# Batched graph network: attention, edge removal, SAGE, GCN and aggregation layers

A Trainium2 kernel in raw Bass, and a series of changes to it. Each change is traced through the code, then its result is given.

The kernel runs its layers as successive phases, each with its own scope of SBUF tensors, PSUM tensors and semaphores and one program per engine queue. Adjacency blocks are loaded in turn into two buffers, and a buffer is refilled only after a semaphore shows that its last reader is done. In gcn_phase the vector engine also turns the adjacency rows of the first ROW_GRAPHS graphs into bits in `K["rowbits"]`. In maxdeg_phase the rows of the remaining graphs are loaded in chunks, compared into `rowbin`, and multiplied with three bf16 parts of the normalised features. Counting semaphores such as `bits_ready`, `h_ready` and `in_used` order the engines, and drains order dependent instructions on one engine.

## The inputs

The reference program's inputs, by name, type and shape:

~~~text
x: float32 [8, 1024, 128]
adj: float32 [8, 1024, 1024]
nodemask: int32 [8, 1024]
L0_gnn_W_w: float32 [128, 128]
L0_gnn_W_b: float32 [128]
L0_gnn_a_w: float32 [256]
L0_gnn_a_b: float32 []
L1_gnn_Wr1: float32 [128, 128]
L1_gnn_Wx1: float32 [128, 128]
L1_gnn_b1: float32 [128]
L1_gnn_g1: float32 [128]
L1_gnn_be1: float32 [128]
L1_gnn_Wr2: float32 [128, 128]
L1_gnn_Wx2: float32 [128, 128]
L1_gnn_b2: float32 [128]
L1_gnn_g2: float32 [128]
L1_gnn_be2: float32 [128]
L1_gnn_Wr3: float32 [128, 128]
L1_gnn_Wx3: float32 [128, 128]
L1_gnn_b3: float32 [128]
L1_gnn_g3: float32 [128]
L1_gnn_be3: float32 [128]
L1_gnn_Wl: float32 [384, 128]
L1_gnn_bl: float32 [128]
L2_gnn_weight: float32 [128, 128]
L2_gnn_bias: float32 [128]
L3_gnn_U: float32 [128, 128]
~~~

## The kernel

This version passes the check below. Parts that the changes do not touch are left out, as marked.

~~~python
import itertools
from contextlib import ExitStack
import concourse.bass as bass
from concourse import mybir
ALU = mybir.AluOpType
ACT = mybir.ActivationFunctionType
F32 = mybir.dt.float32
BF16 = mybir.dt.bfloat16
F16 = mybir.dt.float16
I32 = mybir.dt.int32
F8 = mybir.dt.float8e5
U16 = mybir.dt.uint16
AX = mybir.AxisListType.X
P = 128
HALF = 512
LN_EPS = 1e-5
BN_EPS = 1e-5
NORM_EPS = 1e-12
DENSE_ROW = 10.0
FAST_ROUNDS = 4
ROUND = float(2 ** 23)
(V_WB, V_B1, V_B2, V_B3, V_BL, V_G1, V_G2, V_G3, V_E1, V_E2, V_E3, V_BIAS2) = range(12)
NVEC = 12
FLAG_MAX = 0x43000000
ROW_GRAPHS = 3
class Shapes:
    def __init__(self, x, adj):
        self.B, self.N, self.D = x.shape
        self.NB = self.N // P
        self.T = self.B * self.NB
        self.NH = self.N // HALF
        self.HB = HALF // P
        assert self.D == P and self.B % 2 == 0 and self.N % HALF == 0
def per_pair(engine, B, body):
    if B > 2:
        with engine.Fori(0, B // 2 - 1) as g:
            for parity in range(2):
                body(g * 2 + parity, parity, False)
    for parity in range(2):
        body(B - 2 + parity, parity, parity == 1)
def block_rows(tensor3, b, nb):
    g = tensor3[b] if isinstance(b, int) else tensor3[bass.ds(b, 1)].rearrange("o m n -> (o m) n")
    return g[nb * P:(nb + 1) * P, :]
def graph(tensor3, b):
# ... lines 45 to 47 left out
def tiles(tensor, b, nb):
    return tensor[:, bass.ds(b * nb, nb)] if not isinstance(b, int) else tensor[:, b * nb:(b + 1) * nb]
def along_features(col, d):
    return col.unsqueeze(2).to_broadcast([P, col.shape[1], d])
def along_tiles(row, t):
    return row.unsqueeze(1).to_broadcast([P, t, row.shape[1]])
def norm_buffers(sb, sem, tag, NB, D, sink=F32):
    return dict(stat=sb(f"{tag}_stat", [P, 6, NB], F32), junk=None if sink is None else sb(f"{tag}_junk", [P, NB, D], sink),
                mean_ready=sem(f"{tag}_mean_ready"), std_ready=sem(f"{tag}_std_ready"), scale_ready=sem(f"{tag}_scale_ready"),
                passed=sem(f"{tag}_passed"))
def norm_mean(nc, dve, x, w):
    s, v = w["stat"], nc.vector
    v.tensor_reduce(s[:, 0, :], x, AX, ALU.add)
    dve.drain()
    v.tensor_scalar(s[:, 1, :], s[:, 0, :], -1.0 / x.shape[2], None, ALU.mult).then_inc(w["mean_ready"], 1)
def norm_scale(nc, dve, w, b):
    s, v = w["stat"], nc.vector
# ... lines 65 to 84 left out
class GraphStream:
    def __init__(self, z, sb, sem, sources):
        self.B, self.NB, self.sources, self.stage = z.B, z.NB, sources, 0
        self.buffers = [sb(f"adjT{i}", [P, z.NB, z.N], F32) for i in range(2)]
        self.loaded = [sem(f"loaded{i}") for i in range(2)]
    def load(self, sp, source, b, par):
        hb = self.NB // 2
        for c in range(2):
            sp.dma_start(self.buffers[par][:, c * hb:(c + 1) * hb, :],
                         graph(source, b)[:, c * hb:(c + 1) * hb, :]).then_inc(self.loaded[par], 16)
    def wait_loaded(self, engine, b, par):
        engine.wait_ge(self.loaded[par], (b - par) * 16 + (32 + self.stage * self.B * 16))
    def sync_program(self, sp, used, issued):
        if self.stage == 0:
            for b in range(2):
                self.load(sp, self.sources[0], b, b)
        def body(b, par, last):
            more = not (isinstance(b, int) and b >= self.B - 2)
            if more or self.stage + 1 < len(self.sources):
                sp.wait_ge(used, b + 1)
                sp.sem_inc(issued, 1)
                self.load(sp, self.sources[self.stage + (0 if more else 1)], b + 2 if more else par, par)
        per_pair(sp, self.B, body)
class Scope:
    def __init__(self, nc, tag):
        self.nc, self.tag, self.stack = nc, tag, ExitStack()
        self.sems = []
# ... lines 112 to 119 left out
    def sb(self, name, shape, dt):
        return self.stack.enter_context(self.nc.sbuf_tensor(f"{self.tag}_{name}", shape, dt))
    def ps(self, name, shape, dt=F32):
        return self.stack.enter_context(self.nc.psum_tensor(f"{self.tag}_{name}", shape, dt))
    def sem(self, name):
        self.sems.append(self.nc.alloc_semaphore(f"{self.tag}_{name}"))
        return self.sems[-1]
# ... lines 127 to 139 left out
def attention_phase(nc, z, A, K):
    B, N, NB, D, T = z.B, z.N, z.NB, z.D, z.T
    W, PITCH = D + 2, D + 8
    CB = 2
    NC = NB // CB
    NA = 3
    order = [(i + 1) % B for i in range(B)]
    with Scope(nc, "att") as s:
# ... lines 148 to 153 left out
        G = [s.sb(f"G{i}", [P, NB], F32) for i in range(2)]
        E = [s.sb(f"E{i}", [P, NB], F32) for i in range(2)]
# ... lines 156 to 184 left out
        with nc.Block() as block:
            @block.sync
            def _(sp):
                def load_x(i):
                    sp.dma_start(x_rows(i), graph(A["x"], order[i])).then_inc(x_loaded, 16)
                    if i > 0:
                        return
                    sp.wait_ge(x_loaded, 16)
                def load_adjacency(i, c):
                    sl = slice(c * CB, (c + 1) * CB)
                    sp.dma_start(adjT[i % 2][:, sl, :], graph(A["adj_cols"], order[i])[:, sl, :])\
                        .then_inc(chunk_loaded[i % 2][c], 16)
                load_x(0)
                for i in range(2):
                    for c in range(NC):
                        load_adjacency(i, c)
                for i in range(1, B):
                    load_x(i)
                sp.dma_start(maski[:], A["nodemask"].rearrange("b (t p) -> (b t) p", p=P)).then_inc(mask_loaded, 16)
                load_constants(nc, A, K, sp, rest_loaded)
                for i in range(2, B):
                    sp.wait_ge(adj_used, i - 1)
                    for c in range(NC):
                        sp.wait_ge(bits_ready, (i - 2) * NC + c + 1)
                        sp.wait_ge(columns_ready, (i - 2) * NC + c + 1)
                        load_adjacency(i, c)
                sp.wait_ge(rest_loaded, n_rest)
            @block.gpsimd
            def _(pool):
                p = nc.gpsimd
                p.memset(K["eps"][:], LN_EPS).then_inc(set0, 1)
# ... lines 216 to 227 left out
                def products(i):
                    pool.wait_ge(h_ready, i + 1)
                    if i > 0:
                        pool.wait_ge(prod_used, i)
                    for k in range(2):
                        last = p.tensor_tensor(prod[:, k], h[i % 2][:], along_tiles(K["av"][:, k, :], NB), ALU.mult)
                        pool.drain()
                    pool.sem_inc(prod_ready, 1)
                def right_hand_side(i):
                    pool.wait_ge(exp_ready, i + 1)
                    if i >= 2:
                        pool.wait_ge(adj_used, i - 1)
                    p.tensor_copy(rhs[i % 2][:, :, D], E[i % 2][:])
                    p.tensor_tensor(rhs[i % 2][:, :, 0:D], h[i % 2][:], along_features(E[i % 2][:], D), ALU.mult)
                    pool.drain().then_inc(rhs_ready, 1)
                pool.wait_ge(set1, 1)
                for m in (K["ident"], K["ident16"]):
                    p.affine_select(out=m[:], in_=m[:], compare_op=ALU.not_equal, fill=1.0, base=0,
# ... lines 246 to 253 left out
                for m in (dfore, dstep):
                    p.affine_select(out=m[:], in_=m[:], compare_op=ALU.not_equal, fill=1024.0, base=0,
                                    pattern=[[-1, P]], channel_multiplier=1)
                pool.drain().then_inc(shapes_ready, 1)
                pool.wait_ge(av_ready, 1)
                products(0)
                right_hand_side(0)
# ... lines 261 to 267 left out
            def _(pe):
# ... lines 269 to 276 left out
                def attention(i):
# ... lines 278 to 280 left out
                    for k in range(2):
# ... lines 282 to 289 left out
                        mm.then_inc(sums_ready, 1)
                    pe.drain().then_inc(adj_used, 1)
                for i in range(B):
                    attention(i)
# ... lines 294 to 342 left out
            def _(dve):
                v = nc.vector
                def mean(i):
                    dve.wait_ge(x_loaded, 16 * (i + 1) if i == 0 else 16 * B)
                    if i > 0:
                        dve.wait_ge(h_ready, i)
                    norm_mean(nc, dve, x_rows(i), w)
                def score_sums(i):
# ... lines 351 to 354 left out
                    dve.sem_inc(prod_used, 1)
                def bits(i, c):
                    dve.wait_ge(chunk_loaded[i % 2][c], 16 * (i // 2 + 1))
                    sl = slice(c * CB, (c + 1) * CB)
                    v.tensor_scalar(K["T8"][:, order[i], sl, :], adjT[i % 2][:, sl, :], 0.0, None, ALU.is_gt, saturate=False).then_inc(bits_ready, 1)
                def finish(i, k):
                    n = i * 2 + k
                    a = acc[n % NA]
                    tile = order[i] * NB + 4 * k
                    dve.wait_ge(sums_ready, n + 1)
                    v.tensor_copy(K["rowsum"][:, tile:tile + 4].rearrange("p (k e) -> p k e", e=2), a[:, :, :, D + 1])
                    gk = G[i % 2][:, 4 * k:4 * k + 4].rearrange("p (k e) -> p k e", e=2)
                    v.tensor_tensor(q4[:, 0], a[:, :, :, D], gk, ALU.mult)
                    dve.drain()
                    v.reciprocal(q4[:, 1], q4[:, 0])
                    dve.drain()
                    v.tensor_tensor(q4[:, 2], q4[:, 1], gk, ALU.mult)
                    dve.drain()
                    for e in range(4):
                        xs = K["X"][:, tile + e, :]
                        last = v.scalar_tensor_tensor(xs, a[:, e // 2, e % 2, 0:D], q4[:, 2, e // 2, e % 2:e % 2 + 1], xs,
                                                      ALU.mult, ALU.add)
                    dve.drain().then_inc(sums_done, 1)
# ... lines 378 to 418 left out
def removal_phase(nc, z, A, K):
    B, N, NB = z.B, z.N, z.NB
    R, SLOW, RING, TF = FAST_ROUNDS, P, 6, 5
# ... lines 422 to 752 left out
def keep_phase(nc, z, A, K, scratch):
    B, N, NB, NH, HB = z.B, z.N, z.NB, z.NH, z.HB
# ... lines 755 to 757 left out
    NR, NM = 4, 3
    NC, CB = NB // 2, 2
    NP, NW = len(pieces), NB * NH
    T8 = K["T8"]
    with Scope(nc, "keep") as s:
# ... lines 763 to 774 left out
        with nc.Block() as block:
            @block.sync
            def _(sp):
                def load_adjacency(b, c):
                    sl = slice(c * CB, (c + 1) * CB)
                    sp.dma_start(adjT[b % 2][:, sl, :], graph(A["adj_cols"], b)[:, sl, :]).then_inc(chunk_loaded[b % 2][c], 16)
                for c in range(NC):
                    load_adjacency(1, c)
                for b in range(B):
                    for c in range(NC):
                        sl = slice(c * CB, (c + 1) * CB)
                        sp.wait_ge(masked, b * NW + (c + 1) * CB * NH)
                        sp.dma_start(graph(scratch["keptT"], b)[:, sl, :], adjT[b % 2][:, sl, :]).then_inc(stored[c], 16)
                    if b + 2 < B:
                        for c in range(NC):
                            sp.wait_ge(stored[c], b * 16 + 16)
                            sp.wait_ge(summed, b * (NB - 1) + (c + 1) * CB - 1)
                            load_adjacency(b + 2, c)
                for c in range(NC):
                    sp.wait_ge(stored[c], 16 * B)
# ... lines 795 to 847 left out
            def _(act):
                for b in range(B):
                    for q, (nb, lo, hi) in enumerate(pieces):
                        n = b * NP + q
                        act.wait_ge(rank_ready, n + 1)
                        if n >= NR:
                            act.wait_ge(dist_done, n - NR + 1)
                        tile = b * NB + nb
                        nc.scalar.activation(dist[n % NR][:, 0:hi - lo], prank[n % NR][:, 0:hi - lo], ACT.Abs,
                                             bias=K["kb"][:, tile:tile + 1])
                        act.drain().then_inc(dist_ready, 1)
            @block.vector
            def _(dve):
                v = nc.vector
                def removals(b, first, last):
                    if b >= 2:
                        dve.wait_ge(low_turned, b - 1)
                    for q in range(first, last):
# ... lines 866 to 868 left out
                        v.tensor_scalar(low[b % 2][:, low0[nb] + lo:low0[nb] + hi], dist[n % NR][:, 0:hi - lo],
                                        K["kd"][:, tile:tile + 1], None, ALU.is_equal).then_inc(low_ready, 1)
                        dve.drain().then_inc(dist_done, 1)
                removals(0, 0, NP)
# ... lines 873 to 896 left out
def sage_phase(nc, z, A, K, stream, layer):
    B, N, NB, NH, HB, D = z.B, z.N, z.NB, z.NH, z.HB, z.D
    first = layer == 0
    with Scope(nc, f"sage{layer}") as s:
# ... lines 901 to 924 left out
        with nc.Block() as block:
            @block.sync
            def _(sp):
                stream.sync_program(sp, sem["adj_used"], sem["issued"])
            @block.tensor
            def _(pe):
                t = nc.tensor
                def body(b, par, last):
                    pe.wait_ge(sem["h_ready"], b + 1)
                    for ib in range(NB):
                        mm = t.transpose(tp[:, ib * P:(ib + 1) * P], h[par][:, ib, :], K["ident"][:])
                    mm.then_inc(sem["tp_ready"], 1)
                    stream.wait_loaded(pe, b, par)
                    for hf in range(NH):
                        for jb in range(NB):
                            mm = t.matmul(agg[:, hf * HALF:(hf + 1) * HALF], h[par][:, jb, :],
                                          adjT[par][:, jb, hf * HALF:(hf + 1) * HALF], start=(jb == 0), stop=(jb == NB - 1))
                        mm.then_inc(sem["agg_half"], 1)
                    pe.drain().then_inc(sem["adj_used"], 1)
                    pe.wait_ge(sem["hT_ready"], b + 1)
                    pe.wait_ge(sem["o_read"], b + 1)
                    if not first:
                        for ib in range(NB):
                            mm = t.matmul(o1[:, ib, :], hT[:, ib * P:(ib + 1) * P], K["Wl"][:, layer - 1, :], start=True, stop=True)
                        mm.then_inc(sem["y_ready"], 1)
                    for ib in range(NB):
                        mm = t.matmul(o2[:, ib, :], hT[:, ib * P:(ib + 1) * P], K[f"Wx{layer}"][:], start=True, stop=True)
                    mm.then_inc(sem["o2_ready"], 1)
                    if not first:
                        pe.wait_ge(sem["y_read"], b + 1)
                    for hf in range(NH):
                        pe.wait_ge(sem["aggT_half"], b * NH + hf + 1)
                        for ib in range(hf * HB, (hf + 1) * HB):
                            mm = t.matmul(o1[:, ib, :], aggT[:, ib * P:(ib + 1) * P], K[f"Wr{layer}"][:], start=True, stop=True)
                    mm.then_inc(sem["o1_ready"], 1)
# ... lines 960 to 964 left out
            def _(act):
                def x_tile(b):
                    return lambda t: K["X"][:, bass.ds(b * NB + t, 1)].rearrange("p o d -> p (o d)")
                def body(b, par, last):
                    act.wait_ge(sem["tp_ready"], b + 1)
                    nc.scalar.activation(hT[:], tp[:], ACT.Copy).then_inc(sem["hT_ready"], 1)
                    if first and not last:
                        norm_apply(nc, act, x_tile(b + 1), h[1 - par][:], w, b + 1, sem["h_ready"])
                        if not (isinstance(b, int) and b + 2 >= B):
                            norm_root(nc, act, K, x_tile(b + 2), w, b + 2, D)
                    for hf in range(NH):
                        act.wait_ge(sem["agg_half"], b * NH + hf + 1)
                        sl = slice(hf * HALF, (hf + 1) * HALF)
                        nc.scalar.activation(aggT[:, sl], agg[:, sl], ACT.Copy).then_inc(sem["aggT_half"], 1)
                    act.drain()
                    act.wait_ge(sem["out_ready"], b + 1)
                    for ib in range(NB):
                        nc.scalar.activation(junk[:, ib, :], o[:, ib, :], ACT.Square, accum_out=nrm[:, 0, ib:ib + 1])
                    act.drain()
                    nc.scalar.activation(nrm[:, 1, :], nrm[:, 0, :], ACT.Sqrt).then_inc(sem["len_ready"], 1)
                    act.wait_ge(sem["w_ready"], b + 1)
                    act.sem_inc(sem["passed"], 1)
                    for ib in range(NB):
                        last_r = nc.scalar.activation(r[:, bass.ds(b * NB + ib, 1)].rearrange("p o d -> p (o d)"), o[:, ib, :],
                                                      ACT.Relu, scale=nrm[:, 4, ib:ib + 1])
                    last_r.then_inc(sem["r_ready"], 1)
# ... lines 991 to 997 left out
            @block.gpsimd
            def _(pool):
                nc.gpsimd.memset(onesf[:], 1.0).then_inc(sem["ones_ready"], 1)
            @block.vector
            def _(dve):
# ... lines 1003 to 1005 left out
                def prepare(b, par):
                    if first:
                        norm_mean(nc, dve, tiles(K["X"], b, NB), w)
                        norm_scale(nc, dve, w, b)
                    else:
                        v.tensor_tensor(t1[:], tiles(r, b, NB), along_tiles(K["bnscale"], NB), ALU.mult)
                        dve.drain()
                        v.tensor_tensor(h[par][:], t1[:], along_tiles(K["bnshift"], NB), ALU.add).then_inc(sem["h_ready"], 1)
                        dve.drain()
                def finish(b, par):
                    cols = bass.ds(b * NB, NB)
                    if not first:
                        dve.wait_ge(sem["y_ready"], b + 1)
                        v.tensor_tensor(t1[:], o1[:], along_features(K["mask2"][:, cols], D), ALU.mult).then_inc(sem["y_read"], 1)
                        dve.drain()
                        v.tensor_tensor(tiles(K["X"], b, NB), tiles(K["X"], b, NB), t1[:], ALU.add)
                        dve.drain()
                    dve.wait_ge(sem["o2_ready"], b + 1)
                    v.tensor_tensor(o[:], o2[:], along_tiles(K["vec"][:, V_B1 + layer, :], NB), ALU.add)
                    dve.wait_ge(sem["o1_ready"], b + 1)
                    v.tensor_tensor(t1[:], o1[:], along_features(K["rdeg"][:, cols], D), ALU.mult)
                    dve.drain().then_inc(sem["o_read"], 1)
                    v.tensor_tensor(o[:], o[:], t1[:], ALU.add).then_inc(sem["out_ready"], 1)
                    dve.wait_ge(sem["len_ready"], b + 1)
                    v.tensor_scalar(nrm[:, 2, :], nrm[:, 1, :], NORM_EPS, None, ALU.max)
                    dve.drain()
                    v.reciprocal(nrm[:, 3, :], nrm[:, 2, :])
                    dve.drain()
                    v.tensor_tensor(nrm[:, 4, :], nrm[:, 3, :], K["mask"][:, cols], ALU.mult).then_inc(sem["w_ready"], 1)
# ... lines 1035 to 1043 left out
                if first:
                    prepare(1, 1)
                def body(b, par, last):
                    if first:
                        if not (isinstance(b, int) and b + 2 >= B):
                            prepare(b + 2, par)
                    elif not last:
                        prepare(b + 1, 1 - par)
                    finish(b, par)
                    batch_sums(b)
                per_pair(dve, B, body)
                for i in range(2):
                    last = v.tensor_reduce(tot[:, i, :], acc[:, i].rearrange("p t d -> p d t"), AX, ALU.add)
                last.then_inc(sem["tot_ready"], 1)
                dve.wait_ge(sem["totals"], 1)
                n_all = float(B * N)
                v.tensor_scalar(mv[:, 0, :], o1[:, 0, :], 1.0 / n_all, None, ALU.mult)
                v.tensor_scalar(mv[:, 1, :], o1[:, 1, :], 1.0 / n_all, None, ALU.mult)
                dve.drain()
                v.tensor_tensor(mv[:, 2, :], mv[:, 0, :], mv[:, 0, :], ALU.mult)
                dve.drain()
                v.tensor_tensor(mv[:, 1, :], mv[:, 1, :], mv[:, 2, :], ALU.subtract)
                dve.drain()
                v.tensor_scalar(mv[:, 1, :], mv[:, 1, :], BN_EPS, None, ALU.add).then_inc(sem["bn_var"], 1)
                dve.wait_ge(sem["bn_std"], 1)
                v.reciprocal(mv[:, 3, :], mv[:, 2, :])
# ... lines 1070 to 1073 left out
                dve.drain()
                v.tensor_tensor(K["bnshift"], K["vec"][:, V_E1 + layer, :], mv[:, 1, :], ALU.subtract)
def gcn_phase(nc, z, A, K, stream):
    B, N, NB, NH, HB, D = z.B, z.N, z.NB, z.NH, z.HB, z.D
    with Scope(nc, "gcn") as s:
        adjT = stream.buffers
        h = s.sb("h", [P, NB, D], F32)
        hT = s.sb("hT", [P, N], F32)
        h3 = s.sb("h3", [P, NB, D], F32)
        t1 = s.sb("t1", [P, NB, D], F32)
        t3 = s.sb("t3", [P, NB, D], F32)
        y = s.sb("y", [P, 4, D], F32)
        sup = [s.sb(f"sup{i}", [P, NB, D], F32) for i in range(2)]
        dinv = s.sb("dinv", [P, z.T], F32)
        dw = s.sb("dw", [P, 3, z.T], F32)
        rowf = [s.sb(f"rowf{i}", [P, N], F32) for i in range(2)]
        row_loaded = [s.sem(f"row_loaded{i}") for i in range(2)]
        row_bits = s.sem("row_bits")
        PER = ROW_GRAPHS * NB // B
        w = norm_buffers(s.sb, s.sem, "n", NB, D, None)
        w["junk"] = K["vec"][:, V_WB:V_B3 + 1, :].rearrange("p a d -> p (a d)").bitcast(BF16).rearrange("p (t d) -> p t d", d=D)
        tp = s.ps("tp", [P, N])
        pr = [s.ps(f"pr{i}", [P, NB, D]) for i in range(2)]
        acc = [s.ps(f"acc{i}", [P, 4, D]) for i in range(2)]
        sem = {n: s.sem(n) for n in (
            "adj_used", "issued", "h3_ready", "h_ready", "tp_ready", "hT_ready", "pr_ready", "sup_ready", "sums_ready",
            "sums_read", "deg_ready", "dinv_ready", "bl_added", "bias_added", "passed")}
        QB = NB // 4
        assert QB == 2
        with nc.Block() as block:
            @block.sync
            def _(sp):
                stream.sync_program(sp, sem["adj_used"], sem["issued"])
            @block.tensor
            def _(pe):
                t = nc.tensor
                def turn(b, k):
                    pe.wait_ge(sem["h_ready" if k else "h3_ready"], b + 1)
                    for ib in range(NB):
                        mm = t.transpose(tp[:, ib * P:(ib + 1) * P], (h if k else h3)[:, ib, :], K["ident"][:])
                    mm.then_inc(sem["tp_ready"], 1)
                def project(b, k):
                    pe.wait_ge(sem["hT_ready"], b * 2 + k + 1)
                    for ib in range(NB):
                        mm = t.matmul(pr[k][:, ib, :], hT[:, ib * P:(ib + 1) * P], K["W2"][:] if k else K["Wl"][:, 2, :],
                                      start=True, stop=True)
                    mm.then_inc(sem["pr_ready"], 1)
                def sums(par, ibs):
# ... lines 1122 to 1129 left out
                turn(1, 0)
                def body(b, par, last):
                    if not last:
                        project(b + 1, 0)
                    pe.wait_ge(sem["sup_ready"], b + 1)
                    stream.wait_loaded(pe, b, par)
                    pe.wait_ge(sem["sums_read"], b * QB + 1)
                    sums(par, range(0, 4)).then_inc(sem["sums_ready"], 1)
                    pe.wait_ge(sem["sums_read"], b * QB + 2)
                    sums(par, range(4, 6))
                    if not last:
                        turn(b + 1, 1)
                    sums(par, range(6, 8)).then_inc(sem["sums_ready"], 1)
                    pe.drain().then_inc(sem["adj_used"], 1)
                    if not last:
                        project(b + 1, 1)
                        if not (isinstance(b, int) and b + 2 >= B):
                            turn(b + 2, 0)
                per_pair(pe, B, body)
            @block.scalar
            def _(act):
                act.wait_ge(sem["deg_ready"], 1)
                nc.scalar.activation(dinv[:], dw[:, 1, :], ACT.Sqrt).then_inc(sem["dinv_ready"], 1)
                def prepare(b):
                    act.wait_ge(sem["tp_ready"], b * 2 + 1)
                    nc.scalar.activation(hT[:], tp[:], ACT.Copy).then_inc(sem["hT_ready"], 1)
                    def x(t):
                        return K["X"][:, bass.ds(b * NB + t, 1)].rearrange("p o d -> p (o d)")
                    norm_root(nc, act, K, x, w, b, D)
                    norm_apply(nc, act, x, h[:], w, b, sem["h_ready"])
                    act.wait_ge(sem["tp_ready"], b * 2 + 2)
                    nc.scalar.activation(hT[:], tp[:], ACT.Copy).then_inc(sem["hT_ready"], 1)
                def body(b, par, last):
                    if not last:
                        prepare(b + 1)
                prepare(0)
                per_pair(act, B, body)
            @block.gpsimd
            def _(pool):
                g = nc.gpsimd
                def prepare(b):
                    x = tiles(K["X"], b, NB)
                    cols = bass.ds(b * NB, NB)
                    g.tensor_tensor(t3[:], tiles(K["r"], b, NB), along_tiles(K["bnscale"], NB), ALU.mult)
                    pool.drain()
                    g.tensor_tensor(h3[:], t3[:], along_tiles(K["bnshift"], NB), ALU.add)
                    pool.drain().then_inc(sem["h3_ready"], 1)
                    g.tensor_tensor(t3[:], along_tiles(K["vec"][:, V_BL, :], NB), along_features(K["mask"][:, cols], D), ALU.mult)
                    pool.drain()
                    g.tensor_tensor(x, x, t3[:], ALU.add)
                    pool.drain().then_inc(sem["bl_added"], 1)
                def load_row(q):
                    if q >= 2:
                        pool.wait_ge(row_bits, q - 1)
                    pool.dma_start(rowf[q % 2][:], block_rows(A["adj_rows"], q // NB, q % NB)).then_inc(row_loaded[q % 2], 16)
                load_row(0)
                load_row(1)
                prepare(0)
                def body(b, par, last):
                    ahead = range(b * PER + 2, min(b * PER + PER + 2, ROW_GRAPHS * NB))
                    for q in ahead[:1]:
                        load_row(q)
                    if not last:
                        pool.wait_ge(sem["tp_ready"], b * 2 + 1)
                        prepare(b + 1)
                    for q in ahead[1:]:
                        load_row(q)
                    pool.wait_ge(sem["h_ready"], b + 1)
                    x = tiles(K["X"], b, NB)
                    g.tensor_tensor(x, x, along_tiles(K["vec"][:, V_BIAS2, :], NB), ALU.add)
                    pool.drain().then_inc(sem["bias_added"], 1)
                for b in range(B):
                    body(b, b % 2, b == B - 1)
            @block.vector
            def _(dve):
                v = nc.vector
                dve.sem_inc(sem["sums_read"], 2)
                v.tensor_scalar(dw[:, 0, :], K["rowsum"][:], 1.0, None, ALU.add)
                dve.drain()
                v.tensor_scalar(dw[:, 2, :], dw[:, 0, :], 0.0, None, ALU.is_equal)
                dve.drain()
                v.tensor_tensor(dw[:, 0, :], dw[:, 0, :], dw[:, 2, :], ALU.add)
                dve.drain()
                v.reciprocal(dw[:, 1, :], dw[:, 0, :]).then_inc(sem["deg_ready"], 1)
                v.tensor_scalar(dw[:, 2, :], dw[:, 2, :], -1.0, 1.0, ALU.mult, ALU.add)
                dve.wait_ge(sem["dinv_ready"], 1)
                dve.drain()
                v.tensor_tensor(dinv[:], dinv[:], dw[:, 2, :], ALU.mult)
# ... lines 1218 to 1220 left out
                    cols = bass.ds(b * NB, NB)
                    dve.wait_ge(sem["pr_ready"], b * 2 + 1)
                    v.tensor_tensor(t1[:], pr[0][:], along_features(K["mask2"][:, cols], D), ALU.mult)
                    dve.drain()
                    dve.wait_ge(sem["bl_added"], b + 1)
                    v.tensor_tensor(x, x, t1[:], ALU.add)
                    dve.drain()
                    norm_mean(nc, dve, x, w)
                    norm_scale(nc, dve, w, b)
                def support(b, par):
                    dve.wait_ge(sem["pr_ready"], b * 2 + 2)
                    v.tensor_tensor(sup[par][:], pr[1][:], along_features(dinv[:, bass.ds(b * NB, NB)], D), ALU.mult)
                    dve.drain().then_inc(sem["sup_ready"], 1)
                def row_compare(b, k):
                    q = b * PER + k
                    dve.wait_ge(row_loaded[q % 2], 16 * (q // 2 + 1))
                    v.tensor_scalar(K["rowbits"][:, q // NB, q % NB, :], rowf[q % 2][:], 0.0, None, ALU.is_gt, saturate=False)\
                        .then_inc(row_bits, 1)
                def finish(b, par):
                    for k in range(QB):
                        dve.wait_ge(sem["sums_ready"], b * QB + k + 1)
                        cols = bass.ds(b * NB + 4 * k, 4)
                        xs = K["X"][:, cols]
                        v.tensor_tensor(y[:], acc[k][:], sup[par][:, 4 * k:4 * k + 4, :], ALU.add)
                        dve.drain().then_inc(sem["sums_read"], 1)
                        v.tensor_tensor(y[:], y[:], along_features(dinv[:, cols], D), ALU.mult)
                        dve.drain()
                        if k == 0:
                            dve.wait_ge(sem["bias_added"], b + 1)
                        v.tensor_tensor(xs, xs, y[:], ALU.add)
                        dve.drain()
                normalise(0)
                support(0, 0)
                def body(b, par, last):
                    row_compare(b, 0)
                    if not last:
                        normalise(b + 1)
                    for k in range(1, PER):
                        row_compare(b, k)
                    finish(b, par)
                    if not last:
                        support(b + 1, 1 - par)
                for b in range(B):
                    body(b, b % 2, b == B - 1)
def maxdeg_phase(nc, z, A, K, out):
    B, N, NB, NH, HB, D = z.B, z.N, z.NB, z.NH, z.HB, z.D
    NC, G = NB // 2, ROW_GRAPHS
    with Scope(nc, "l3") as s:
        rows = [s.sb(f"rows{i}", [P, NB, N], F32) for i in range(2)]
        rowbin = [s.sb(f"rowbin{i}", [P, NB, N], F8) for i in range(2)]
        h = s.sb("h", [P, NB, D], F32)
        rest = s.sb("rest", [P, NB, D], F32)
        parts = [s.sb(f"parts{i}", [P, 3, NB, D], BF16) for i in range(2)]
        aggT = s.sb("aggT", [P, N], F32)
        y = s.sb("y", [P, NB, D], F32)
        res = [s.sb(f"res{i}", [P, NB, D], F32) for i in range(2)]
        rcol = s.sb("rcol", [P, z.T], F32)
        w = norm_buffers(s.sb, s.sem, "n", NB, D)
        agg = [s.ps(f"agg{i}", [P, N]) for i in range(2)]
        pr = s.ps("pr", [P, NB, D])
        sem = {n: s.sem(n) for n in (
            "in_used", "issued", "normalised", "h_ready", "agg_half", "aggT_half", "pr_ready", "pr_read", "res_ready", "res_free", "stored")}
        chunk_loaded = [[s.sem(f"chunk_loaded{i}_{c}") for c in range(NC)] for i in range(2)]
        bits_ready = s.sem("bits_ready")
        with nc.Block() as block:
            @block.sync
            def _(sp):
                def load(b, par, c):
                    sl = slice(c * 2, c * 2 + 2)
                    sp.dma_start(rows[par][:, sl, :], graph(A["adj_rows"], b)[:, sl, :]).then_inc(chunk_loaded[par][c], 16)
                for b in range(G, B):
                    for c in range(NC):
                        if b >= G + 2:
                            sp.wait_ge(bits_ready, (b - 2 - G) * NC + c + 1)
                        load(b, b % 2, c)
            @block.gpsimd
            def _(pool):
                pool.sem_inc(sem["res_free"], 2)
                def body(b, par, last):
                    pool.wait_ge(sem["res_ready"], b + 1)
                    pool.dma_start(graph(out, b), res[par][:]).then_inc(sem["stored"], 16)
                    pool.wait_ge(sem["stored"], b * 16 + 16)
                    pool.sem_inc(sem["res_free"], 1)
                per_pair(pool, B, body)
            @block.tensor
            def _(pe):
                t = nc.tensor
                def body(b, par, last):
                    pe.wait_ge(sem["h_ready"], b + 1)
                    if b >= G:
                        pe.wait_ge(bits_ready, (b - G) * NC + NC)
                    bits = rowbin[par][:] if b >= G else K["rowbits"][:, b]
                    for hf in range(NH):
                        sl = slice(hf * HALF, (hf + 1) * HALF)
                        for jb in range(NB):
                            for q in range(3):
                                mm = t.matmul(agg[par][:, sl], parts[par][:, q, jb, :], bits[:, jb, sl],
                                              start=(jb == 0 and q == 0), stop=(jb == NB - 1 and q == 2))
                        mm.then_inc(sem["agg_half"], 1)
                    pe.drain().then_inc(sem["in_used"], 1)
                    pe.wait_ge(sem["pr_read"], b + 1)
                    for hf in range(NH):
                        pe.wait_ge(sem["aggT_half"], b * NH + hf + 1)
                        for ib in range(hf * HB, (hf + 1) * HB):
                            mm = t.matmul(pr[:, ib, :], aggT[:, ib * P:(ib + 1) * P], K["U"][:], start=True, stop=True)
                    mm.then_inc(sem["pr_ready"], 1)
                for b in range(B):
                    body(b, b % 2, b == B - 1)
            @block.scalar
            def _(act):
                def x_tile(b):
                    return lambda t: K["X"][:, bass.ds(b * NB + t, 1)].rearrange("p o d -> p (o d)")
                for b in range(2):
                    norm_root(nc, act, K, x_tile(b), w, b, D)
                    norm_apply(nc, act, x_tile(b), h[:], w, b, sem["normalised"])
                def body(b, par, last):
                    for hf in range(NH):
                        act.wait_ge(sem["agg_half"], b * NH + hf + 1)
                        sl = slice(hf * HALF, (hf + 1) * HALF)
                        act.wait_ge(sem["pr_read"], b + 1)
                        nc.scalar.activation(aggT[:, sl], agg[par][:, sl], ACT.Copy).then_inc(sem["aggT_half"], 1)
                    if not (isinstance(b, int) and b + 2 >= B):
                        norm_root(nc, act, K, x_tile(b + 2), w, b + 2, D)
                        norm_apply(nc, act, x_tile(b + 2), h[:], w, b + 2, sem["normalised"])
                per_pair(act, B, body)
            @block.vector
            def _(dve):
                v = nc.vector
                dve.sem_inc(sem["pr_read"], 1)
                v.reciprocal(rcol[:], K["colsum"][:])
                def split(b, par):
                    pt = parts[par]
                    dve.wait_ge(sem["normalised"], b + 1)
                    v.tensor_copy(pt[:, 0], h[:])
                    dve.drain()
                    v.tensor_tensor(rest[:], h[:], pt[:, 0], ALU.subtract)
                    dve.drain()
                    v.tensor_copy(pt[:, 1], rest[:])
                    dve.drain()
                    v.tensor_tensor(pt[:, 2], rest[:], pt[:, 1], ALU.subtract).then_inc(sem["h_ready"], 1)
                    dve.drain()
                def row_bits(b, par):
                    if b >= G + 2:
                        dve.wait_ge(sem["in_used"], b - 1)
                    for c in range(NC):
                        dve.wait_ge(chunk_loaded[par][c], 16 * ((b - G) // 2 + 1))
                        sl = slice(c * 2, c * 2 + 2)
                        v.tensor_scalar(rowbin[par][:, sl, :], rows[par][:, sl, :], 0.0, None, ALU.is_gt, saturate=False)\
                            .then_inc(bits_ready, 1)
                def finish(b, par):
                    cols = bass.ds(b * NB, NB)
                    dve.wait_ge(sem["pr_ready"], b + 1)
                    v.tensor_tensor(y[:], pr[:], along_features(rcol[:, cols], D), ALU.mult)
                    dve.drain().then_inc(sem["pr_read"], 1)
                    dve.wait_ge(sem["res_free"], b + 1)
                    v.scalar_tensor_tensor(res[par][:], y[:], 0.0, tiles(K["X"], b, NB), ALU.max, ALU.add)\
                        .then_inc(sem["res_ready"], 1)
                    dve.drain()
                norm_mean(nc, dve, tiles(K["X"], 0, NB), w)
                norm_scale(nc, dve, w, 0)
                split(0, 0)
                norm_mean(nc, dve, tiles(K["X"], 1, NB), w)
                norm_scale(nc, dve, w, 1)
                def body(b, par, last):
                    if not last:
                        split(b + 1, 1 - par)
                        if b + 1 >= G:
                            row_bits(b + 1, 1 - par)
                    two_ahead = not (isinstance(b, int) and b + 2 >= B)
                    if two_ahead:
                        norm_mean(nc, dve, tiles(K["X"], b + 2, NB), w)
                    finish(b, par)
                    if two_ahead:
                        norm_scale(nc, dve, w, b + 2)
                for b in range(B):
                    body(b, b % 2, b == B - 1)
def build_program(nc, A, out):
    z = Shapes(A["x"], A["adj_rows"])
    B, N, D, T = z.B, z.N, z.D, z.T
    scratch = {"keptT": nc.dram_tensor("keptT", (B, N, N), F32, kind="Internal").ap()}
    with ExitStack() as ctx:
        K = {}
        def resident(name, shape, dt=F32, stack=ctx):
            K[name] = stack.enter_context(nc.sbuf_tensor(f"k_{name}", shape, dt))
# ... lines 1405 to 1419 left out
        with ExitStack() as front:
            resident("ones8", [P, 4], F8, front)
            resident("minus8", [P, P], F8, front)
            resident("ident8", [P, P], F8, front)
            resident("low8", [P, P], F8, front)
# ... lines 1425 to 1441 left out
_VECTORS = ["L0_gnn_W_w", "L0_gnn_W_b", "L0_gnn_a_w", "L0_gnn_a_b", "L1_gnn_Wr1", "L1_gnn_Wx1", "L1_gnn_b1", "L1_gnn_g1",
            "L1_gnn_be1", "L1_gnn_Wr2", "L1_gnn_Wx2", "L1_gnn_b2", "L1_gnn_g2", "L1_gnn_be2", "L1_gnn_Wr3", "L1_gnn_Wx3",
            "L1_gnn_b3", "L1_gnn_g3", "L1_gnn_be3", "L1_gnn_Wl", "L1_gnn_bl", "L2_gnn_weight", "L2_gnn_bias", "L3_gnn_U"]
def kernel(**inputs):
# ... lines 1446 to 1458 left out
    for name, a in arrays.items():
        A[name] = nc.dram_tensor(f"in_{name}", a.shape, _mybir.dt.from_np(a.dtype), kind="ExternalInput").ap()
        feed[f"in_{name}"] = a
    out = nc.dram_tensor("out_x", arrays["x"].shape, F32, kind="ExternalOutput").ap()
# ... lines 1463 to 1466 left out
~~~

## The check

Each version is built for the chip and then run in the instruction-level simulator with its race detector on. The run must end, and the outputs must be finite and agree with the reference within bounds. A version can fail by a data race (a PSUM bank conflict among them), a semaphore race, a deadlock, NaN or inf, wrong values, a read of memory that it has not written, or a refusal by the build. The simulator fills memory that was never written with NaN and refuses most reads of bytes that still belong to an earlier tile.

## Change 1, to the kernel above

~~~diff
--- before.py
+++ after.py
@@ -22,7 +22,7 @@
 (V_WB, V_B1, V_B2, V_B3, V_BL, V_G1, V_G2, V_G3, V_E1, V_E2, V_E3, V_BIAS2) = range(12)
 NVEC = 12
 FLAG_MAX = 0x43000000
-ROW_GRAPHS = 3
+ROW_GRAPHS = 2
 class Shapes:
     def __init__(self, x, adj):
         self.B, self.N, self.D = x.shape
@@ -1086,8 +1086,9 @@
         sup = [s.sb(f"sup{i}", [P, NB, D], F32) for i in range(2)]
         dinv = s.sb("dinv", [P, z.T], F32)
         dw = s.sb("dw", [P, 3, z.T], F32)
-        rowf = [s.sb(f"rowf{i}", [P, N], F32) for i in range(2)]
-        row_loaded = [s.sem(f"row_loaded{i}") for i in range(2)]
+        NF = 3
+        rowf = [s.sb(f"rowf{i}", [P, N], F32) for i in range(NF)]
+        row_loaded = [s.sem(f"row_loaded{i}") for i in range(NF)]
         row_bits = s.sem("row_bits")
         PER = ROW_GRAPHS * NB // B
         w = norm_buffers(s.sb, s.sem, "n", NB, D, None)
@@ -1103,7 +1104,19 @@
         with nc.Block() as block:
             @block.sync
             def _(sp):
-                stream.sync_program(sp, sem["adj_used"], sem["issued"])
+                def load_row(q):
+                    if q >= NF:
+                        sp.wait_ge(row_bits, q - NF + 1)
+                    sp.dma_start(rowf[q % NF][:], block_rows(A["adj_rows"], q // NB, q % NB)).then_inc(row_loaded[q % NF], 16)
+                for q in range(NF):
+                    load_row(q)
+                for b in range(B):
+                    if b + 2 < B:
+                        sp.wait_ge(sem["adj_used"], b + 1)
+                        stream.load(sp, A["adj_cols"], b + 2, b % 2)
+                    for q in range(b * PER + NF, b * PER + PER + NF):
+                        if q < ROW_GRAPHS * NB:
+                            load_row(q)
             @block.tensor
             def _(pe):
                 t = nc.tensor
@@ -1178,28 +1191,18 @@
                     pool.drain()
                     g.tensor_tensor(x, x, t3[:], ALU.add)
                     pool.drain().then_inc(sem["bl_added"], 1)
-                def load_row(q):
-                    if q >= 2:
-                        pool.wait_ge(row_bits, q - 1)
-                    pool.dma_start(rowf[q % 2][:], block_rows(A["adj_rows"], q // NB, q % NB)).then_inc(row_loaded[q % 2], 16)
-                load_row(0)
-                load_row(1)
                 prepare(0)
                 def body(b, par, last):
-                    ahead = range(b * PER + 2, min(b * PER + PER + 2, ROW_GRAPHS * NB))
-                    for q in ahead[:1]:
-                        load_row(q)
                     if not last:
                         pool.wait_ge(sem["tp_ready"], b * 2 + 1)
+                        pool.sem_inc(sem["passed"], 1)
                         prepare(b + 1)
-                    for q in ahead[1:]:
-                        load_row(q)
                     pool.wait_ge(sem["h_ready"], b + 1)
+                    pool.sem_inc(sem["passed"], 1)
                     x = tiles(K["X"], b, NB)
                     g.tensor_tensor(x, x, along_tiles(K["vec"][:, V_BIAS2, :], NB), ALU.add)
                     pool.drain().then_inc(sem["bias_added"], 1)
-                for b in range(B):
-                    body(b, b % 2, b == B - 1)
+                per_pair(pool, B, body)
             @block.vector
             def _(dve):
                 v = nc.vector
@@ -1233,8 +1236,8 @@
                     dve.drain().then_inc(sem["sup_ready"], 1)
                 def row_compare(b, k):
                     q = b * PER + k
-                    dve.wait_ge(row_loaded[q % 2], 16 * (q // 2 + 1))
-                    v.tensor_scalar(K["rowbits"][:, q // NB, q % NB, :], rowf[q % 2][:], 0.0, None, ALU.is_gt, saturate=False)\
+                    dve.wait_ge(row_loaded[q % NF], 16 * (q // NF + 1))
+                    v.tensor_scalar(K["rowbits"][:, q // NB, q % NB, :], rowf[q % NF][:], 0.0, None, ALU.is_gt, saturate=False)\
                         .then_inc(row_bits, 1)
                 def finish(b, par):
                     for k in range(QB):
@@ -1264,10 +1267,10 @@
                     body(b, b % 2, b == B - 1)
 def maxdeg_phase(nc, z, A, K, out):
     B, N, NB, NH, HB, D = z.B, z.N, z.NB, z.NH, z.HB, z.D
-    NC, G = NB // 2, ROW_GRAPHS
+    NC, G, NBIN = NB // 2, ROW_GRAPHS, 3
     with Scope(nc, "l3") as s:
         rows = [s.sb(f"rows{i}", [P, NB, N], F32) for i in range(2)]
-        rowbin = [s.sb(f"rowbin{i}", [P, NB, N], F8) for i in range(2)]
+        rowbin = [s.sb(f"rowbin{i}", [P, NB, N], F8) for i in range(NBIN)]
         h = s.sb("h", [P, NB, D], F32)
         rest = s.sb("rest", [P, NB, D], F32)
         parts = [s.sb(f"parts{i}", [P, 3, NB, D], BF16) for i in range(2)]
@@ -1360,12 +1363,12 @@
                     v.tensor_tensor(pt[:, 2], rest[:], pt[:, 1], ALU.subtract).then_inc(sem["h_ready"], 1)
                     dve.drain()
                 def row_bits(b, par):
-                    if b >= G + 2:
-                        dve.wait_ge(sem["in_used"], b - 1)
+                    if b >= G + NBIN:
+                        dve.wait_ge(sem["in_used"], b - NBIN + 1)
                     for c in range(NC):
                         dve.wait_ge(chunk_loaded[par][c], 16 * ((b - G) // 2 + 1))
                         sl = slice(c * 2, c * 2 + 2)
-                        v.tensor_scalar(rowbin[par][:, sl, :], rows[par][:, sl, :], 0.0, None, ALU.is_gt, saturate=False)\
+                        v.tensor_scalar(rowbin[b % NBIN][:, sl, :], rows[par][:, sl, :], 0.0, None, ALU.is_gt, saturate=False)\
                             .then_inc(bits_ready, 1)
                 def finish(b, par):
                     cols = bass.ds(b * NB, NB)
@@ -1384,8 +1387,8 @@
                 def body(b, par, last):
                     if not last:
                         split(b + 1, 1 - par)
-                        if b + 1 >= G:
-                            row_bits(b + 1, 1 - par)
+                    if G <= b + 2 < B:
+                        row_bits(b + 2, par)
                     two_ahead = not (isinstance(b, int) and b + 2 >= B)
                     if two_ahead:
                         norm_mean(nc, dve, tiles(K["X"], b + 2, NB), w)
~~~

The change cuts ROW_GRAPHS to two, moves the gcn row loads to the sync queue with three rowf buffers, writes a three-deep rowbin, and calls row_bits two graphs ahead. Two things are to be checked: whether the waits on adj_used and row_bits in the gcn sync program can always be met, and whether each matmul in maxdeg_phase reads the rowbin buffer that row_bits filled for its graph.

In gcn_phase rows 0, 1 and 2 are issued freely. Sync pass b, while b + 2 < B, then waits for `adj_used` at b + 1, and each later row q waits for `row_bits` at q - 2, a compare that stands earlier on the vector queue than its own. Taking a batch of eight, PER is 2, so row 2b is issued in sync pass b - 2 and row 2b + 1 in pass b - 1. The latter needs at most `adj_used` at b, hence graph b - 1's sums, which rest on `finish` for graph b - 2, `support` for graph b - 1 and `normalise` for graph b. All three stand on the vector queue before pass b, where those rows are compared, so the waits can be met.

In maxdeg_phase `row_bits(2, 0)` runs in vector pass 0, fills `rowbin[2]` and brings `bits_ready` to 4. For graph 2 the tensor queue waits for `h_ready` at 3 and `bits_ready` at 4, then takes `bits = rowbin[par][:]`, which is `rowbin[0]`. The first writer of `rowbin[0]` is `row_bits(3, 1)` in pass 1, placed after `split(2, 0)`, whose last `tensor_tensor` gives `h_ready` its third count. Nothing that the tensor queue waits for up to graph 2's matmuls comes from that write or from vector work behind it, so they can run first and read bytes this phase has not written.

Verdict: it reads memory that it has not written, or goes out of bounds.

Result: the version read memory that it had not written, or went out of bounds.

~~~text
RuntimeError: Attempt to read data for sbuf tensor l3_rowbin0 (id: 150) accessed memory that's potentially conflicting with
  - stream_adjT1 (line 121, 
~~~

## Change 2, to the kernel above

~~~diff
--- before.py
+++ after.py
@@ -22,7 +22,7 @@
 (V_WB, V_B1, V_B2, V_B3, V_BL, V_G1, V_G2, V_G3, V_E1, V_E2, V_E3, V_BIAS2) = range(12)
 NVEC = 12
 FLAG_MAX = 0x43000000
-ROW_GRAPHS = 3
+ROW_GRAPHS = 2
 class Shapes:
     def __init__(self, x, adj):
         self.B, self.N, self.D = x.shape
@@ -1086,8 +1086,9 @@
         sup = [s.sb(f"sup{i}", [P, NB, D], F32) for i in range(2)]
         dinv = s.sb("dinv", [P, z.T], F32)
         dw = s.sb("dw", [P, 3, z.T], F32)
-        rowf = [s.sb(f"rowf{i}", [P, N], F32) for i in range(2)]
-        row_loaded = [s.sem(f"row_loaded{i}") for i in range(2)]
+        NF = 3
+        rowf = [s.sb(f"rowf{i}", [P, N], F32) for i in range(NF)]
+        row_loaded = [s.sem(f"row_loaded{i}") for i in range(NF)]
         row_bits = s.sem("row_bits")
         PER = ROW_GRAPHS * NB // B
         w = norm_buffers(s.sb, s.sem, "n", NB, D, None)
@@ -1103,7 +1104,19 @@
         with nc.Block() as block:
             @block.sync
             def _(sp):
-                stream.sync_program(sp, sem["adj_used"], sem["issued"])
+                def load_row(q):
+                    if q >= NF:
+                        sp.wait_ge(row_bits, q - NF + 1)
+                    sp.dma_start(rowf[q % NF][:], block_rows(A["adj_rows"], q // NB, q % NB)).then_inc(row_loaded[q % NF], 16)
+                for q in range(NF):
+                    load_row(q)
+                for b in range(B):
+                    if b + 2 < B:
+                        sp.wait_ge(sem["adj_used"], b + 1)
+                        stream.load(sp, A["adj_cols"], b + 2, b % 2)
+                    for q in range(b * PER + NF, b * PER + PER + NF):
+                        if q < ROW_GRAPHS * NB:
+                            load_row(q)
             @block.tensor
             def _(pe):
                 t = nc.tensor
@@ -1178,28 +1191,18 @@
                     pool.drain()
                     g.tensor_tensor(x, x, t3[:], ALU.add)
                     pool.drain().then_inc(sem["bl_added"], 1)
-                def load_row(q):
-                    if q >= 2:
-                        pool.wait_ge(row_bits, q - 1)
-                    pool.dma_start(rowf[q % 2][:], block_rows(A["adj_rows"], q // NB, q % NB)).then_inc(row_loaded[q % 2], 16)
-                load_row(0)
-                load_row(1)
                 prepare(0)
                 def body(b, par, last):
-                    ahead = range(b * PER + 2, min(b * PER + PER + 2, ROW_GRAPHS * NB))
-                    for q in ahead[:1]:
-                        load_row(q)
                     if not last:
                         pool.wait_ge(sem["tp_ready"], b * 2 + 1)
+                        pool.sem_inc(sem["passed"], 1)
                         prepare(b + 1)
-                    for q in ahead[1:]:
-                        load_row(q)
                     pool.wait_ge(sem["h_ready"], b + 1)
+                    pool.sem_inc(sem["passed"], 1)
                     x = tiles(K["X"], b, NB)
                     g.tensor_tensor(x, x, along_tiles(K["vec"][:, V_BIAS2, :], NB), ALU.add)
                     pool.drain().then_inc(sem["bias_added"], 1)
-                for b in range(B):
-                    body(b, b % 2, b == B - 1)
+                per_pair(pool, B, body)
             @block.vector
             def _(dve):
                 v = nc.vector
@@ -1233,8 +1236,8 @@
                     dve.drain().then_inc(sem["sup_ready"], 1)
                 def row_compare(b, k):
                     q = b * PER + k
-                    dve.wait_ge(row_loaded[q % 2], 16 * (q // 2 + 1))
-                    v.tensor_scalar(K["rowbits"][:, q // NB, q % NB, :], rowf[q % 2][:], 0.0, None, ALU.is_gt, saturate=False)\
+                    dve.wait_ge(row_loaded[q % NF], 16 * (q // NF + 1))
+                    v.tensor_scalar(K["rowbits"][:, q // NB, q % NB, :], rowf[q % NF][:], 0.0, None, ALU.is_gt, saturate=False)\
                         .then_inc(row_bits, 1)
                 def finish(b, par):
                     for k in range(QB):
@@ -1264,10 +1267,10 @@
                     body(b, b % 2, b == B - 1)
 def maxdeg_phase(nc, z, A, K, out):
     B, N, NB, NH, HB, D = z.B, z.N, z.NB, z.NH, z.HB, z.D
-    NC, G = NB // 2, ROW_GRAPHS
+    NC, G, NBIN = NB // 2, ROW_GRAPHS, 3
     with Scope(nc, "l3") as s:
         rows = [s.sb(f"rows{i}", [P, NB, N], F32) for i in range(2)]
-        rowbin = [s.sb(f"rowbin{i}", [P, NB, N], F8) for i in range(2)]
+        rowbin = [s.sb(f"rowbin{i}", [P, NB, N], F8) for i in range(NBIN)]
         h = s.sb("h", [P, NB, D], F32)
         rest = s.sb("rest", [P, NB, D], F32)
         parts = [s.sb(f"parts{i}", [P, 3, NB, D], BF16) for i in range(2)]
@@ -1309,7 +1312,7 @@
                     pe.wait_ge(sem["h_ready"], b + 1)
                     if b >= G:
                         pe.wait_ge(bits_ready, (b - G) * NC + NC)
-                    bits = rowbin[par][:] if b >= G else K["rowbits"][:, b]
+                    bits = rowbin[b % NBIN][:] if b >= G else K["rowbits"][:, b]
                     for hf in range(NH):
                         sl = slice(hf * HALF, (hf + 1) * HALF)
                         for jb in range(NB):
@@ -1365,7 +1368,7 @@
                     for c in range(NC):
                         dve.wait_ge(chunk_loaded[par][c], 16 * ((b - G) // 2 + 1))
                         sl = slice(c * 2, c * 2 + 2)
-                        v.tensor_scalar(rowbin[par][:, sl, :], rows[par][:, sl, :], 0.0, None, ALU.is_gt, saturate=False)\
+                        v.tensor_scalar(rowbin[b % NBIN][:, sl, :], rows[par][:, sl, :], 0.0, None, ALU.is_gt, saturate=False)\
                             .then_inc(bits_ready, 1)
                 def finish(b, par):
                     cols = bass.ds(b * NB, NB)
@@ -1384,8 +1387,8 @@
                 def body(b, par, last):
                     if not last:
                         split(b + 1, 1 - par)
-                        if b + 1 >= G:
-                            row_bits(b + 1, 1 - par)
+                    if G <= b + 2 < B:
+                        row_bits(b + 2, par)
                     two_ahead = not (isinstance(b, int) and b + 2 >= B)
                     if two_ahead:
                         norm_mean(nc, dve, tiles(K["X"], b + 2, NB), w)
~~~

The change cuts ROW_GRAPHS to two, moves gcn row loads to the sync queue with three rowf buffers, indexes a three-deep rowbin by b % NBIN, and runs row_bits two graphs ahead. Two things are to be checked: whether row_bits' unchanged in_used wait can be met from its earlier call site, and whether the gcn sync program delivers every rowf row without a circular wait.

`row_bits(b + 2, par)` runs in vector pass b and, from b = 2 on, waits for `in_used` at b + 1, the drain behind graph b's aggregation matmuls. These need `h_ready` at b + 1, from `split` of graph b in pass b - 1, and the bits of graph b, from pass b - 2. Before them, graph b - 1's projection and its `aggT` copies need `pr_read` at b: one initial count plus `finish` of graphs 0 to b - 2. All of this precedes pass b, so the wait is met. It also protects the buffer, since from b = 3 on `rowbin[(b + 2) % 3]` was last read by graph b - 1, and passes 0 to 2 use each buffer for the first time.

In gcn_phase rows 0 to 2 go out first. With a batch of eight, PER is 2 and sync pass b adds rows 2b + 3 and 2b + 4, stopping at row 15, so each of 16 rows is loaded once. Row q refills its slot after compare q - 3, which stands earlier on the vector queue than compare q. Row 2b + 1 is issued in pass b - 1, at most behind `adj_used` at b, whose sums need from the vector queue `normalise` of graph b, `support` of graph b - 1 and `finish` of graph b - 2, all before vector pass b. No circle forms.

Verdict: it passes the check.

Result: the version passed the check.

## Change 3, to the kernel above

~~~diff
--- before.py
+++ after.py
@@ -22,7 +22,7 @@
 (V_WB, V_B1, V_B2, V_B3, V_BL, V_G1, V_G2, V_G3, V_E1, V_E2, V_E3, V_BIAS2) = range(12)
 NVEC = 12
 FLAG_MAX = 0x43000000
-ROW_GRAPHS = 3
+ROW_GRAPHS = 2
 class Shapes:
     def __init__(self, x, adj):
         self.B, self.N, self.D = x.shape
~~~

The change lowers ROW_GRAPHS from three to two, so gcn_phase prepares row bits for two graphs and maxdeg_phase loads and compares the rest. Two things are to be checked: whether PER and the ahead ranges in gcn_phase still load and compare each row block exactly once without a circular wait, and whether the chunk_loaded, bits_ready and in_used counts in maxdeg_phase hold with G at two.

NB is 8, so there are now 16 row blocks. Taking a batch of eight, PER is 2: the pool queue issues rows 0 and 1, then `ahead` in pass b is rows 2b + 2 and 2b + 3, ending at 15. The vector queue compares rows 2b and 2b + 1 in pass b, so each row is loaded and compared once. Row 2b + 2 waits for `row_compare(b, 0)`, which stands before `normalise(b + 1)`, the consumer of the pool's `prepare(b + 1)`. Row 2b + 3 waits for `row_compare(b, 1)`, which stands before `finish(b, par)`, the consumer of `bias_added`. Neither side waits on something behind its own wait.

In maxdeg_phase G is 2. Graphs 2 and 3 are the first loads of `rows[0]` and `rows[1]`, and `16 * ((b - G) // 2 + 1)` gives 16 for both and 32 for 4 and 5, matching the loads. Each graph from 2 on adds 4 to `bits_ready`, so the matmul wait (b - 2) * 4 + 4 covers its own bits. From b = 4, `in_used` at b - 1 proves that graph b - 2, the last reader of `rowbin[par]`, has drained. That drain needs vector work only up to pass b - 3, while `row_bits` waits in pass b - 1.

Verdict: it passes the check.

Result: the version passed the check.
